# A change to a kernel

A Trainium2 kernel in raw Bass. Each change is traced through the code before it is run; then its result is given, and at the end why.

## The inputs

From the reference program:

~~~python
kernel_name = 'mk_adj_preln_d1_adj_r2_bc9330'
_drawn_inputs = setup_inputs
def setup_inputs(seed: int=0):
    np.random.seed(seed)
    _w = jnp.asarray
    def _rec_inputs():
        import jax
        import jax.numpy as jnp
        _gk = jax.random.key(seed)
        x = -0.0002928 + 1 * jax.random.normal(jax.random.fold_in(_gk, 1), (64, 128, 256), jnp.float32)
        _a = jax.random.bernoulli(jax.random.fold_in(_gk, 2), 0.125, (64, 128, 128))
        adj = _a.astype(jnp.int32)
        return (x, adj)
    x, adj = _rec_inputs()
    def _L0_gnn_setup():
        import jax, jax.numpy as jnp
        import numpy as np
        L = 3
        D = 256
        B, N = (8, 512)
        EPS = 1e-05
        def layernorm(x, gamma, beta):
            mu = jnp.mean(x, axis=-1, keepdims=True)
            var = jnp.var(x, axis=-1, keepdims=True)
            return (x - mu) * jax.lax.rsqrt(var + EPS) * gamma + beta
        key = jax.random.key(seed)
        ks = jax.random.split(key, 12)
        s = 1.0 / np.sqrt(D)
        node_features = jax.random.normal(ks[0], (B, N, D), dtype=jnp.float32)
        adjacency_matrix = jax.random.randint(ks[1], (B, N, N), 0, 2, dtype=jnp.int32)
        return {'node_features': node_features, 'adjacency_matrix': adjacency_matrix, 'attn_w': jax.random.normal(ks[2], (L, 2 * D), dtype=jnp.float32) * (1.0 / np.sqrt(2 * D)), 'attn_b': jax.random.normal(ks[3], (L,), dtype=jnp.float32) * 0.01, 'W1': jax.random.normal(ks[4], (L, D, 4 * D), dtype=jnp.float32) * s, 'b1': jnp.zeros((L, 4 * D), dtype=jnp.float32), 'W2': jax.random.normal(ks[5], (L, 4 * D, D), dtype=jnp.float32) * (1.0 / np.sqrt(4 * D)), 'b2': jnp.zeros((L, D), dtype=jnp.float32), 'g1': jnp.ones((L, D), dtype=jnp.float32), 'beta1': jnp.zeros((L, D), dtype=jnp.float32), 'g2': jnp.ones((L, D), dtype=jnp.float32), 'beta2': jnp.zeros((L, D), dtype=jnp.float32)}
    _L0_gnn_all = _L0_gnn_setup()
    _L0_gnn_in = {k: v for k, v in _L0_gnn_all.items() if k in ('attn_w', 'attn_b', 'W1', 'b1', 'W2', 'b2', 'g1', 'beta1', 'g2', 'beta2')}
    del _L0_gnn_all
    return {'x': x, 'adj': adj, 'L0_gnn_attn_w': _L0_gnn_in['attn_w'], 'L0_gnn_attn_b': _L0_gnn_in['attn_b'], 'L0_gnn_W1': _L0_gnn_in['W1'], 'L0_gnn_b1': _L0_gnn_in['b1'], 'L0_gnn_W2': _L0_gnn_in['W2'], 'L0_gnn_b2': _L0_gnn_in['b2'], 'L0_gnn_g1': _L0_gnn_in['g1'], 'L0_gnn_beta1': _L0_gnn_in['beta1'], 'L0_gnn_g2': _L0_gnn_in['g2'], 'L0_gnn_beta2': _L0_gnn_in['beta2']}
def setup_inputs(seed=0):
    import zlib
    import numpy as np
    out = dict(_drawn_inputs(seed))
    spreads = {'L0_gnn_b1': (0.0, 0.1),
     'L0_gnn_b2': (0.0, 0.1),
     'L0_gnn_g1': (1.0, 0.2),
     'L0_gnn_beta1': (0.0, 0.1),
     'L0_gnn_g2': (1.0, 0.2),
     'L0_gnn_beta2': (0.0, 0.1)}
    factors = {'L0_gnn_attn_b': 64.0}
    for name, (base, spread) in spreads.items():
        noise = np.random.default_rng([zlib.crc32(name.encode()), seed]).standard_normal(out[name].shape)
        drawn = base * np.exp(spread * noise) if base else spread * noise
        out[name] = jnp.asarray(drawn.astype(out[name].dtype))
    for name, factor in factors.items():
        out[name] = (out[name] * factor).astype(out[name].dtype)
    return out
~~~

## The kernel

This version passes the check below. Parts that the changes do not touch are left out, as marked.

~~~python
from contextlib import ExitStack
import concourse.bass as bass
from concourse import mybir
from concourse.alu_op_type import AluOpType as ALU
ACT = mybir.ActivationFunctionType
AX_X = mybir.AxisListType.X
F32 = mybir.dt.float32
F32R = mybir.dt.float32r
BF16 = mybir.dt.bfloat16
I32 = mybir.dt.int32
U8 = mybir.dt.uint8
P = 128
GPI = 4
TOK = GPI * P
EPS = 1e-5
SLOPE = 0.2
BIG = 3.0e38
POOL_CHUNKS = (0, 7)
LAG = 2
HEAD = 4
def gnn_kernel(nc, x, adj, attn_w, attn_b, W1, b1, W2, b2, g1, beta1, g2, beta2, out):
    B, N, D = x.shape
    L, _, HID = W1.shape
    assert N == P and D % P == 0 and HID % P == 0 and B % GPI == 0
    ITEMS = B // GPI
    KD = D // P
    KH = HID // P
    BANKS = GPI * D // 512
    PER = GPI // BANKS
    STEPS = L * ITEMS
    assert KH == 8 and ITEMS % 2 == 0 and BANKS == 2 and KD == 2 and GPI * P == 512
    with ExitStack() as ctx:
        def sb(name, shape, dt=F32):
            return ctx.enter_context(nc.sbuf_tensor(name, shape, dt))
        def ps(name, shape):
            return ctx.enter_context(nc.psum_tensor(name, shape, F32))
        def sem(name):
            return ctx.enter_context(nc.semaphore(name))
        xs = sb("xs", [P, ITEMS, GPI, D])
        masked = sb("masked", [P, ITEMS, GPI, P], U8)
# ... lines 41 to 46 left out
        W2raw = sb("W2raw", [P, KH, D])
        ab = sb("ab", [P, L])
        rows = sb("rows", [P, 2, 7, D])
        b1c = sb("b1c", [P, L, KH])
        g1c = sb("g1c", [P, L, KD])
        be1c = sb("be1c", [P, L, KD])
# ... lines 53 to 55 left out
        ssc = sb("ssc", [P, 2, GPI])
# ... lines 57 to 63 left out
        hres = [sb(f"hres{b}", [P, GPI, D]) for b in range(2)]
        hT = sb("hT", [P, KD, TOK])
        Hhi = [sb(f"Hhi{b}", [P, KD, TOK], F32R) for b in range(2)]
        Hlo = [sb(f"Hlo{b}", [P, KD, TOK], F32R) for b in range(2)]
        G = sb("G", [P, 2, TOK])
# ... lines 69 to 85 left out
        nmr1 = sb("nmr1", [P, GPI])
        mhalf = sb("mhalf", [P, GPI])
        mone = sb("mone", [P, GPI])
        epsc = sb("epsc", [P, GPI])
        warm = sb("warm", [P, GPI])
        U = ps("U", [P, 2, 512])
        F = ps("F", [P, 2, BANKS, 512])
        T = ps("T", [P, 2, 512])
        s_const = sem("s_const")
        s_const2 = sem("s_const2")
        s_rows = sem("s_rows")
        s_rows2 = sem("s_rows2")
        cb_ready = sem("cb_ready")
        s_w1raw = sem("s_w1raw")
        s_w2raw = sem("s_w2raw")
        s_x = [sem(f"s_x{n}") for n in range(HEAD)]
        s_xn = sem("s_xn")
        s_res = sem("s_res")
        s_adj = sem("s_adj")
# ... lines 105 to 116 left out
        big_ready = sem("big_ready")
# ... lines 118 to 120 left out
        sj_stored = sem("sj_stored")
        sj_loaded = sem("sj_loaded")
        t_ready = sem("t_ready")
# ... lines 124 to 129 left out
        r_done = sem("r_done")
# ... lines 131 to 133 left out
        n1_done = sem("n1_done")
        ht_psum = sem("ht_psum")
        h_act = sem("h_act")
        h_lo = sem("h_lo")
# ... lines 138 to 146 left out
        bn2 = sem("bn2")
        mv2_done = sem("mv2_done")
        f_free = sem("f_free")
        rs2_steps = sem("rs2_steps")
        x_done = sem("x_done")
        o_ready = sem("o_ready")
        x_g = x.rearrange("(i q) n d -> i n q d", q=GPI)
        out_g = out.rearrange("(i q) n d -> i n q d", q=GPI)
        adj_g = adj.rearrange("(i q) n m -> i n q m", q=GPI)
        CONSTS, CONSTS2, ROWS = 2, 3, 11
        G2, BE2, G1, CB, B2 = 2, 3, 4, 5, 6
        def row(l, j):
            return rows[:, l % 2, j, :]
        def row4(l, j):
            return rows[:, l % 2, j, :].unsqueeze(1).broadcast_to([P, GPI, D])
        sj_dram = nc.dram_tensor("sj_dram", [P, GPI], F32, kind="Internal").ap()
        def steps(engine, body):
            for l in range(L):
                head = 3 if l == 0 else 1
                tail = ITEMS - 5 if l == 0 else ITEMS - 3
                for i in range(head):
                    body(l, i, i % 2)
                with engine.Fori(0, (tail - head) // 2) as j:
                    body(l, 2 * j + head, 1)
                    body(l, 2 * j + head + 1, 0)
                for i in range(tail, ITEMS):
                    body(l, i, i % 2)
        def at(l, i, off):
            n = l * ITEMS + i + off
            if isinstance(n, int) and not 0 <= n < STEPS:
                return None
            return n
        def group(l, i, off):
            return (i + off) % ITEMS if isinstance(i, int) else i + off
        def layer(l, i, off):
            return (l * ITEMS + i + off) // ITEMS if isinstance(i, int) else l
        def input_group(l, i, off):
            return i + off if l == 0 and (not isinstance(i, int) or i + off < ITEMS) else None
        def last_of_layer(l, i):
            return isinstance(i, int) and i == ITEMS - 1 and l < L - 1
        def first_of_layer(l, i):
            return isinstance(i, int) and i == 0
        def after(engine, semaphore, value):
            if not isinstance(value, int) or value > 0:
                engine.wait_ge(semaphore, value)
        def wait_glo(engine, n, c):
            if c in POOL_CHUNKS:
                engine.wait_ge(glo_pool, 2 * n + POOL_CHUNKS.index(c) + 1)
            else:
                engine.wait_ge(glo_ready, (KH - 2) * n + c)
        block = ctx.enter_context(nc.Block())
        @block.sync
        def _(sp):
            def load_x(n):
                if isinstance(n, int):
                    sp.dma_start(xs[:, n, :, :], x_g[n, :, :, :]).then_inc(s_x[n], 16)
                else:
                    sp.wait_ge(s_xn, 16 * (n - HEAD))
                    sp.dma_start(xs[:, n, :, :], x_g[n, :, :, :]).then_inc(s_xn, 16)
            def load_adj(n):
                if not (isinstance(n, int) and n == 0):
                    sp.wait_ge(mask_done, n)
                sp.dma_start(adjin[:, :, :], adj_g[n, :, :, :]).then_inc(s_adj, 16)
            load_x(0)
            def load_aw(l, done):
                sp.dma_start(rows[:, l % 2, 0:2, :].rearrange("p a d -> p (a d)"),
                             attn_w[l].partition_broadcast(P)).then_inc(done, 16)
            def load_rows(l, done):
                for j, src in ((G2, g2), (BE2, beta2), (G1, g1), (CB, beta1), (B2, b2)):
                    sp.dma_start(row(l, j), src[l].partition_broadcast(P)).then_inc(done, 16)
            load_x(1)
            load_aw(0, s_const)
            sp.dma_start(ab[:, :], attn_b.partition_broadcast(P)).then_inc(s_const, 16)
            load_adj(0)
            sp.dma_start(W1raw[:, :, :], W1[0].rearrange("(k p) f -> p k f", p=P)).then_inc(s_w1raw, 16)
            load_x(2)
            load_adj(1)
            for dst, src in ((g1c, g1), (be1c, beta1), (b1c, b1)):
                sp.dma_start(dst[:, :, :], src.rearrange("l (k p) -> p l k", p=P),
                             allow_slow_non_contiguous=True).then_inc(s_const2, 16)
            load_x(3)
            sp.dma_start(W2raw[:, :, :], W2[0].rearrange("(c p) d -> p c d", p=P)).then_inc(s_w2raw, 16)
            load_rows(0, s_rows)
            load_aw(1, s_rows)
            load_rows(1, s_rows)
            load_adj(2)
            load_adj(3)
            with sp.Fori(HEAD, ITEMS) as n:
                load_x(n)
                load_adj(n)
            def load_weights(l):
                sp.wait_ge(w1_ready, KH * l)
                sp.wait_ge(w2_ready, KH * l)
                sp.dma_start(W1raw[:, :, :], W1[l].rearrange("(k p) f -> p k f", p=P)).then_inc(s_w1raw, 16)
                sp.dma_start(W2raw[:, :, :], W2[l].rearrange("(c p) d -> p c d", p=P)).then_inc(s_w2raw, 16)
            load_weights(1)
            sp.wait_ge(x_done, GPI * ITEMS)
            load_aw(2, s_rows2)
            load_rows(2, s_rows2)
            load_weights(2)
            sp.dma_start(xin[:, :, :], x_g[0, :, :, :]).then_inc(s_res, 16)
            with sp.Fori(0, ITEMS - 1) as g:
                sp.wait_ge(o_ready, g + 1)
                sp.dma_start(xin[:, :, :], x_g[g + 1, :, :, :]).then_inc(s_res, 16)
                sp.dma_start(out_g[g, :, :, :], xs[:, g, :, :]).then_inc(s_out, 16)
            for q in range(0, GPI, 2):
                sp.wait_ge(x_done, GPI * (STEPS - 1) + q + 1)
                sp.dma_start(out_g[ITEMS - 1, :, q, :], xs[:, ITEMS - 1, q, :]).then_inc(s_out, 16)
            sp.wait_ge(s_out, 16 * (ITEMS - 1 + GPI))
        @block.gpsimd
        def _(pool):
# ... lines 258 to 264 left out
            def rstd(n, mv, mv_done, ve, rs, steps_sem):
                pool.wait_ge(mv_done, GPI * (n + 1))
                if steps_sem is in_rs:
                    after(pool, x0_done, GPI * n)
                nc.gpsimd.tensor_tensor(ve[:, :], mv[:, :, 1], epsc[:, :], ALU.add).then_inc(steps_sem, 1)
                pool.wait_ge(steps_sem, 2 * n + 1)
                nc.gpsimd.tensor_tensor(rs[:, :], ve[:, :], mhalf[:, :], ALU.pow).then_inc(steps_sem, 1)
            def rstd1(n):
                pool.wait_ge(mv1_done, GPI * (n + 1))
                after(pool, n1_done, GPI * n)
                nc.gpsimd.tensor_tensor(ve1[:, :], mv1[:, :, 1], epsc[:, :], ALU.add).then_inc(rs1_steps, 1)
                nc.gpsimd.tensor_tensor(nm1[:, :], mv1[:, :, 0], mone[:, :], ALU.mult).then_inc(rs1_steps, 1)
                pool.wait_ge(rs1_steps, 4 * n + 2)
                nc.gpsimd.tensor_tensor(rs1[:, :], ve1[:, :], mhalf[:, :], ALU.pow).then_inc(rs1_steps, 1)
                pool.wait_ge(rs1_steps, 4 * n + 3)
                nc.gpsimd.tensor_tensor(nmr1[:, :], nm1[:, :], rs1[:, :], ALU.mult).then_inc(rs1_steps, 1)
            def split_h(n, p):
                after(pool, u_ready, KH * (n - 1))
                for k in range(KD):
                    pool.wait_ge(h_act, 2 * (KD * n + k) + 2)
                    nc.gpsimd.tensor_tensor(Hlo[p][:, k, :], hT[:, k, :], Hhi[p][:, k, :].bitcast(F32),
                                            ALU.subtract).then_inc(h_lo, 1)
            def split_g(n, c):
                pool.wait_ge(gelu_done, 2 * (KH * n + c) + 2)
                nc.gpsimd.tensor_tensor(Glo[c % 4][:, :], G[:, c % 2, :], Ghi[c % 4][:, :].bitcast(F32),
                                        ALU.subtract).then_inc(glo_pool, 1)
            rstd(0, mv0, in_mv, ve0, rs0, in_rs)
            rstd(1, mv0, in_mv, ve0, rs0, in_rs)
            rstd1(0)
            rstd(2, mv0, in_mv, ve0, rs0, in_rs)
            split_h(0, 0)
            rstd(3, mv0, in_mv, ve0, rs0, in_rs)
            def output(n, g):
                pool.wait_ge(x_done, GPI * (n + 1))
                pool.wait_ge(s_res, 16 * (g + 1))
                nc.gpsimd.tensor_tensor(xs[:, g, :, :], xs[:, g, :, :], xin[:, :, :], ALU.add).then_inc(o_ready, 1)
            def body(l, i, p):
                nxt, prev = at(l, i, 1), at(l, i, -1)
                split_g(at(l, i, 0), 0)
                if nxt is not None:
                    rstd1(nxt)
                if input_group(l, i, 4) is not None:
                    rstd(input_group(l, i, 4), mv0, in_mv, ve0, rs0, in_rs)
                if prev is not None:
                    rstd(prev, mv2, mv2_done, ve2, rs2, rs2_steps)
                if nxt is not None:
                    split_h(nxt, 1 - p)
                finished = prev is not None and layer(l, i, -1) == L - 1
                if finished and nxt is None:
                    output(prev, group(l, i, -1))
                split_g(at(l, i, 0), KH - 1)
                if finished and nxt is not None:
                    output(prev, group(l, i, -1))
            steps(pool, body)
            for b in range(BANKS):
                two = slice(b * PER, (b + 1) * PER)
                pool.wait_ge(mv2_done, GPI * (STEPS - 1) + (b + 1) * PER)
                nc.gpsimd.tensor_tensor(ve2[:, two], mv2[:, two, 1], epsc[:, two], ALU.add).then_inc(rs2_steps, 1)
                pool.wait_ge(rs2_steps, 2 * (STEPS - 1) + 2 * b + 1)
                nc.gpsimd.tensor_tensor(rs2[:, two], ve2[:, two], mhalf[:, two], ALU.pow).then_inc(rs2_steps, 1)
        @block.scalar
        def _(act):
            def features(n):
                act.wait_ge(in_nmr, n + 1)
                for q in range(GPI):
                    nc.scalar.activation(xs[:, n, q, :], xs[:, n, q, :], ACT.Relu, bias=nmr[:, q:q + 1],
                                         scale=rs0[:, q:q + 1]).then_inc(x0_done, 1)
            def exps(n):
                act.wait_ge(max_steps, 3 * (n + 1))
                after(act, et_ready, n)
                after(act, rden_ready, n)
                for q in range(GPI):
                    nc.scalar.activation(e[:, q, :], t[:, :, q], ACT.Exp, bias=negm[:, q:q + 1],
                                         accum_out=den[:, q:q + 1]).then_inc(exp_done, 1)
            def add_si(n, p):
                act.wait_ge(s_copied, n + 1)
                act.wait_ge(sj_loaded, 16 * (n - 1))
                for q in range(GPI):
                    nc.scalar.activation(t[:, :, q], t[:, :, q], ACT.Identity, bias=ssc[:, p, q:q + 1]).then_inc(t_ready, 1)
            def store_sj(n, g):
                act.wait_ge(dots_done, 2 * GPI * (n + 1))
                after(act, sj_loaded, 16 * (n - 2))
                nc.scalar.dma_start(sj_dram, sij[:, g, GPI:2 * GPI]).then_inc(sj_stored, 16)
            def load_sj(n):
                act.wait_ge(sj_stored, 16 * (n - 1))
                act.wait_ge(exp_done, GPI * n)
                nc.scalar.dma_start(t[:, :, :].rearrange("p j q -> p (j q)"),
                                    sj_dram.rearrange("j q -> (j q)").partition_broadcast(P)).then_inc(sj_loaded, 16)
            def copy_eT(n, rows_e=T):
                act.wait_ge(et_ready, n + 1)
                after(act, agg_ready, BANKS * n)
                nc.scalar.copy(eT[:, :, :], rows_e[:, 1, :].rearrange("p (q j) -> p q j", q=GPI)).then_inc(et_copied, 1)
            def normalise1(n, rt=r):
                act.wait_ge(rs1_steps, 4 * n + 4)
                for q in range(GPI):
                    nc.scalar.activation(rt[:, q, :], rt[:, q, :], ACT.Identity, bias=nmr1[:, q:q + 1],
                                         scale=rs1[:, q:q + 1]).then_inc(n1_done, 1)
            def affine_h(n, l, p, rows_h=T):
                after(act, h_lo, KD * n)
                after(act, u_ready, KH * (n - 1))
                for k in range(KD):
                    act.wait_ge(ht_psum, KD * n + k + 1)
                    for dst in (hT, Hhi[p]):
                        nc.scalar.activation(dst[:, k, :], rows_h[:, k, :], ACT.Identity, bias=be1c[:, l, k:k + 1],
                                             scale=g1c[:, l, k:k + 1]).then_inc(h_act, 1)
            def w1_hi_part(l, c0, c1):
                act.wait_ge(s_w1raw, 16 * (l + 1))
                if l:
                    act.wait_ge(u_ready, KH * (ITEMS * l - 1) + c1)
                cols = slice(c0 * P, c1 * P)
                nc.scalar.copy(W1hi[:, :, cols], W1raw[:, :, cols]).then_inc(w1_hi, c1 - c0)
            def w2_hi_part(l, c0, c1):
                act.wait_ge(s_w2raw, 16 * (l + 1))
                if l:
                    act.wait_ge(w2_done, KH * (ITEMS * l - 1) + c1)
                nc.scalar.copy(W2hi[:, c0:c1, :], W2raw[:, c0:c1, :]).then_inc(w2_hi, c1 - c0)
            def gelu(n, l, c):
                m = KH * n + c
                act.wait_ge(u_ready, m + 1)
                if c >= 2:
                    wait_glo(act, n, c - 2)
                elif not isinstance(n, int) or n > 0:
                    wait_glo(act, n - 1, KH + c - 2)
                nc.scalar.activation(G[:, c % 2, :], U[:, c % 2, :], ACT.Gelu, bias=b1c[:, l, c:c + 1]).then_inc(gelu_done, 1)
                after(act, w2_done, m - 3)
                nc.scalar.activation(Ghi[c % 4][:, :], U[:, c % 2, :], ACT.Gelu, bias=b1c[:, l, c:c + 1]).then_inc(gelu_done, 1)
            act.wait_ge(s_id, 3)
            nc.scalar.activation(warm[:, :], epsc[:, :], ACT.Exp)
            features(0)
            features(1)
            w1_hi_part(0, 0, KH)
            exps(0)
            copy_eT(0)
            exps(1)
            copy_eT(1, U)
            w2_hi_part(0, 0, 4)
            normalise1(0, xin)
            act.wait_ge(s_const2, 16 * CONSTS2)
            affine_h(0, 0, 0, F[:, 1, :, :])
            features(2)
            def body(l, i, p):
                n, nxt, far, last = at(l, i, 0), at(l, i, 1), at(l, i, 2), at(l, i, 3)
                for c in range(KH):
                    gelu(n, l, c)
                    start = l == 0 and isinstance(i, int) and i == 0
                    if c == 1 and start:
                        features(3)
                        store_sj(far, 2)
                        load_sj(far)
                    if c == 1:
                        if last_of_layer(l, i):
                            w1_hi_part(l + 1, 0, 2)
                        if first_of_layer(l, i):
                            w2_hi_part(l, 4, 5)
                    if c == 2 and nxt is not None:
                        normalise1(nxt)
                        if start:
                            add_si(far, 0)
                    if c == 3:
                        if last is not None:
                            store_sj(last, group(l, i, 3))
                        if nxt is not None:
                            affine_h(nxt, layer(l, i, 1), 1 - p)
                    if c == 4:
                        if start:
                            exps(far)
                        if last is not None:
                            load_sj(last)
                        if input_group(l, i, 4) is not None:
                            features(input_group(l, i, 4))
                    if c == 5:
                        if last is not None:
                            add_si(last, 1 - p)
                        if last_of_layer(l, i):
                            w1_hi_part(l + 1, 2, 5)
                        if first_of_layer(l, i):
                            w2_hi_part(l, 5, KH)
                    if c == 6:
                        if far is not None:
                            copy_eT(far)
                        if last_of_layer(l, i):
                            w1_hi_part(l + 1, 5, 7)
                    if c == KH - 1:
                        if last is not None:
                            exps(last)
                        if last_of_layer(l, i):
                            w1_hi_part(l + 1, 7, KH)
                            w2_hi_part(l + 1, 0, 4)
            steps(act, body)
            for q in range(1, GPI, 2):
                act.wait_ge(x_done, GPI * (STEPS - 1) + q + 1)
                nc.scalar.dma_start(out_g[ITEMS - 1, :, q, :], xs[:, ITEMS - 1, q, :]).then_inc(s_out, 16)
        @block.vector
        def _(dve):
            dve.wait_ge(s_id, 5)
            def dots(m, g, l, qs=range(GPI)):
                if l:
                    dve.wait_ge(x_done, GPI * (m - ITEMS + 1))
                if l == 2:
                    dve.wait_ge(s_rows2, 16 * 6)
                for q in qs:
                    if l == 0:
                        dve.wait_ge(x0_done, GPI * m + q + 1)
                    for a in range(2):
                        k = 2 * q + a
                        if k >= 2:
                            dve.wait_ge(dots_done, 2 * GPI * m + k - 1)
                        nc.vector.scalar_tensor_tensor(
                            out=junk[:, k % 2, :], in0=xs[:, g, q, :], scalar=1.0, in1=row(l, a), op0=ALU.mult,
                            op1=ALU.mult, accum_out=sij[:, g, a * GPI + q:a * GPI + q + 1]).then_inc(dots_done, 1)
            def statistics0(n):
                if isinstance(n, int) and n < HEAD:
                    dve.wait_ge(s_x[n], 16)
                    after(dve, in_mv, GPI * n)
                else:
                    dve.wait_ge(s_xn, 16 * (n - HEAD + 1))
                for q in range(GPI):
                    nc.vector.bn_stats(st0[:, q, :], xs[:, n, q, :]).then_inc(in_bn, 1)
            def aggregate0(n):
                for q in range(GPI):
                    nc.vector.bn_aggr(mv0[:, q, :], st0[:, q, :]).then_inc(in_mv, 1)
            def minus_mean(n):
                dve.wait_ge(in_rs, 2 * n + 2)
                nc.vector.scalar_tensor_tensor(out=nmr[:, :], in0=mv0[:, :, 0], scalar=-1.0, in1=rs0[:, :],
                                               op0=ALU.mult, op1=ALU.mult).then_inc(in_nmr, 1)
            def mask(n):
                dve.wait_ge(s_adj, 16 * (n + 1))
                nc.vector.scalar_tensor_tensor(
                    out=masked[:, n, :, :], in0=adjin[:, :, :], scalar=-1.0,
                    in1=ident[:, :].unsqueeze(1).broadcast_to([P, GPI, P]), op0=ALU.mult,
                    op1=ALU.is_ge).then_inc(mask_done, 1)
            def copy_s(n, g, p, l):
                dve.wait_ge(dots_done, 2 * GPI * (n + 1))
                after(dve, t_ready, GPI * (n - 1))
                nc.vector.tensor_scalar(ssc[:, p, :], sij[:, g, 0:GPI], ab[:, l:l + 1], None, ALU.add).then_inc(s_copied, 1)
            def big_mask(n):
                dve.wait_ge(mask_done, n + 1)
                nc.vector.tensor_scalar(hres[n][:, :, 0:P], masked[:, n, :, :], -BIG, None, ALU.mult).then_inc(big_ready, 1)
            def scores(n, rows_s):
                dve.wait_ge(s_copied, n + 1)
                dve.wait_ge(big_ready, n + 1)
                dve.wait_ge(sjb_ready, n + 1)
                after(dve, exp_done, GPI * n)
                for q in range(GPI):
                    nc.vector.scalar_tensor_tensor(
                        out=t[:, :, q], in0=rows_s[:, 0, q * P:(q + 1) * P], scalar=ssc[:, n, q:q + 1],
                        in1=hres[n][:, q, 0:P], op0=ALU.add, op1=ALU.add).then_inc(t_ready, 1)
                dve.wait_ge(t_ready, GPI * (n + 1))
                leaky(n, 2)
                maximum(n)
            def mask_scores(n, g, l):
                if l == 0:
                    dve.wait_ge(mask_done, n + 1)
                dve.wait_ge(t_ready, GPI * (n + 1))
                nc.vector.scalar_tensor_tensor(out=t[:, :, :], in0=masked[:, g, :, :].rearrange("p q j -> p j q"),
                                               scalar=-BIG, in1=t[:, :, :], op0=ALU.mult,
                                               op1=ALU.add).then_inc(max_steps, 1)
            def leaky(n, count):
                nc.vector.scalar_tensor_tensor(out=t[:, :, :], in0=t[:, :, :], scalar=SLOPE, in1=t[:, :, :],
                                               op0=ALU.mult, op1=ALU.max).then_inc(max_steps, count)
            def maximum(n):
                dve.wait_ge(max_steps, 3 * n + 2)
                nc.vector.tensor_reduce(negm[:, :], t[:, :, :].rearrange("p j q -> p q j"), AX_X, ALU.max,
                                        negate=True).then_inc(max_steps, 1)
            def leaky_max(n):
                dve.wait_ge(max_steps, 3 * n + 1)
                leaky(n, 1)
                maximum(n)
            def reciprocal(n):
                dve.wait_ge(exp_done, GPI * (n + 1))
                nc.vector.reciprocal(rden[:, :], den[:, :]).then_inc(rden_ready, 1)
# ... lines 536 to 545 left out
            def statistics1(n, rt=r):
                for q in range(GPI):
                    dve.wait_ge(r_done, GPI * n + q + 1)
                    nc.vector.bn_stats(st1[:, q, :], rt[:, q, :]).then_inc(bn1, 1)
            def aggregate1(n):
                for q in range(GPI):
                    nc.vector.bn_aggr(mv1[:, q, :], st1[:, q, :]).then_inc(mv1_done, 1)
            def split_g(n, c):
                m = KH * n + c
                dve.wait_ge(gelu_done, 2 * m + 2)
                nc.vector.tensor_tensor(Glo[c % 4][:, :], G[:, c % 2, :], Ghi[c % 4][:, :].bitcast(F32),
                                        ALU.subtract).then_inc(glo_ready, 1)
            def add_rows(l):
                nc.vector.tensor_tensor(row(l, CB), row(l, CB), row(l, B2), ALU.add).then_inc(cb_ready, 1)
            def h_rows(n, p, l, rt=r):
                dve.wait_ge(n1_done, GPI * (n + 1))
                after(dve, x2_done, n - 1)
                nc.vector.tensor_tensor(hres[p][:, :, :], rt[:, :, :], row4(l, G1), ALU.mult).then_inc(hres_steps, 1)
                dve.wait_ge(hres_steps, 2 * n + 1)
                nc.vector.tensor_tensor(hres[p][:, :, :], hres[p][:, :, :], row4(l, CB), ALU.add).then_inc(hres_steps, 1)
            def f_of(p, q):
                return F[:, p, q // PER, (q % PER) * D:(q % PER + 1) * D]
            def residual2(n, p):
                dve.wait_ge(hres_steps, 2 * (n + 1))
                dve.wait_ge(w2_done, KH * (n + 1))
                nc.vector.tensor_tensor(F[:, p, :, :], F[:, p, :, :],
                                        hres[p][:, :, :].rearrange("p (b q) d -> p b (q d)", q=PER), ALU.add).then_inc(x2_done, 1)
            def statistics2(n, p):
                dve.wait_ge(x2_done, n + 1)
                for q in range(GPI):
                    nc.vector.bn_stats(st2[:, q, :], f_of(p, q)).then_inc(bn2, 1)
            def aggregate2(n):
                for q in range(GPI):
                    nc.vector.bn_aggr(mv2[:, q, :], st2[:, q, :]).then_inc(mv2_done, 1)
            def centre2(n, g, p, l):
                for q in range(GPI):
                    dve.wait_ge(mv2_done, GPI * n + q + 1)
                    nc.vector.scalar_tensor_tensor(out=xs[:, g, q, :], in0=f_of(p, q), scalar=mv2[:, q, 0:1],
                                                   in1=row(l, G2), op0=ALU.subtract, op1=ALU.mult).then_inc(f_free, 1)
            def finish2(n, g, l):
                dve.wait_ge(rs2_steps, 2 * n + 2)
                for q in range(GPI):
                    dve.wait_ge(f_free, GPI * n + q + 1)
                    nc.vector.scalar_tensor_tensor(out=xs[:, g, q, :], in0=xs[:, g, q, :], scalar=rs2[:, q:q + 1],
                                                   in1=row(l, BE2), op0=ALU.mult, op1=ALU.add).then_inc(x_done, 1)
            def w1_lo(l, c0, c1):
                dve.wait_ge(w1_hi, KH * l + c1)
                cols = slice(c0 * P, c1 * P)
                nc.vector.tensor_tensor(W1lo[:, :, cols], W1raw[:, :, cols], W1hi[:, :, cols].bitcast(F32),
                                        ALU.subtract).then_inc(w1_ready, c1 - c0)
            def w2_lo(l, c0, c1):
                dve.wait_ge(w2_hi, KH * l + c1)
                nc.vector.tensor_tensor(W2lo[:, c0:c1, :], W2raw[:, c0:c1, :], W2hi[:, c0:c1, :].bitcast(F32),
                                        ALU.subtract).then_inc(w2_ready, c1 - c0)
            def input_moments(n):
                statistics0(n)
                dve.wait_ge(in_bn, GPI * (n + 1))
                aggregate0(n)
# ... lines 604 to 608 left out
            aggregate0(1)
            dve.wait_ge(s_const, 16 * CONSTS)
            dots(0, 0, 0, range(2))
            minus_mean(1)
# ... lines 613 to 625 left out
            dve.wait_ge(bn1, GPI)
            aggregate1(0)
            w1_lo(0, 0, 2)
            statistics0(2)
            w1_lo(0, 2, 4)
            dve.wait_ge(in_bn, GPI * 3)
            aggregate0(2)
            w1_lo(0, 4, KH)
            mask(2)
            statistics0(3)
            minus_mean(2)
            dve.wait_ge(in_bn, GPI * 4)
            dve.wait_ge(in_nmr, 3)
            aggregate0(3)
            reciprocal(1)
            residual(1, 1)
            dve.wait_ge(mv1_done, GPI)
            statistics1(1)
            dve.wait_ge(bn1, GPI * 2)
            dve.wait_ge(rs1_steps, 2)
# ... lines 646 to 651 left out
            def body(l, i, p):
# ... lines 653 to 655 left out
                for c in range(KH):
# ... lines 657 to 662 left out
                    if c == 0:
# ... lines 664 to 667 left out
                        if first_of_layer(l, i) and not start:
                            w1_lo(l, 7, KH)
                        if last is not None and not start:
                            dots(last, group(l, i, 3), layer(l, i, 3), range(1))
                        if nxt is not None and not start:
                            aggregate1(nxt)
                        if last is not None and not start:
                            dots(last, group(l, i, 3), layer(l, i, 3), range(1, GPI))
                        if first_of_layer(l, i):
                            w2_lo(l, 2 if start else 0, 4)
                    if c == 1:
                        if start:
                            dots(last, group(l, i, 3), layer(l, i, 3))
                        if new is not None:
                            statistics0(new)
                        if prev is not None:
                            residual2(prev, 1 - p)
                    if c == 2:
                        if new is not None:
                            aggregate0(new)
                        if prev is not None:
                            statistics2(prev, 1 - p)
# ... lines 690 to 692 left out
                            w2_lo(l, 4, 5)
                        if new is not None:
                            minus_mean(new)
                    if c == 3:
                        if prev is not None:
                            aggregate2(prev)
                        if l == 1 and isinstance(i, int) and i == ITEMS - 1:
                            dve.wait_ge(cb_ready, L)
                        if start:
                            mask_scores(far, group(l, i, 2), 0)
                            leaky_max(far)
                            dve.wait_ge(s_rows, 16 * ROWS)
                            add_rows(0)
                            add_rows(1)
                            dve.wait_ge(cb_ready, 2)
                            h_rows(n, p, l, xin)
                        if nxt is not None:
                            h_rows(nxt, 1 - p, layer(l, i, 1))
                        if last is not None:
                            copy_s(last, group(l, i, 3), 1 - p, layer(l, i, 3))
# ... lines 713 to 729 left out
                        if start:
                            reciprocal(far)
                        if last is not None:
                            leaky_max(last)
                        if l == 1 and isinstance(i, int) and i == ITEMS - 2:
                            add_rows(2)
                    if c == KH - 1:
                        if last_of_layer(l, i):
                            w1_lo(l + 1, 5, 7)
            steps(dve, body)
            last = STEPS - 1
            dve.wait_ge(s_res, 16 * ITEMS)
            nc.vector.tensor_tensor(xin[:, :, :], xin[:, :, :],
                                    row4(L - 1, BE2), ALU.add).then_inc(xb_ready, 1)
            lp = last % 2
            dve.wait_ge(hres_steps, 2 * STEPS)
            for b in range(BANKS):
                dve.wait_ge(half_done, b + 1)
                nc.vector.tensor_tensor(F[:, lp, b, :], F[:, lp, b, :],
                                        hres[lp][:, b * PER:(b + 1) * PER, :].rearrange("p q d -> p (q d)"),
                                        ALU.add).then_inc(x2_done, 1)
                dve.wait_ge(x2_done, last + b + 1)
                for q in range(b * PER, (b + 1) * PER):
# ... lines 753 to 757 left out
            for b in range(BANKS):
                for q in range(b * PER, (b + 1) * PER):
                    dve.wait_ge(mv2_done, GPI * last + q + 1)
                    nc.vector.scalar_tensor_tensor(out=xs[:, ITEMS - 1, q, :], in0=f_of(lp, q), scalar=mv2[:, q, 0:1],
                                                   in1=row(L - 1, G2), op0=ALU.subtract, op1=ALU.mult).then_inc(f_free, 1)
                dve.wait_ge(rs2_steps, 2 * last + 2 * b + 2)
                for q in range(b * PER, (b + 1) * PER):
# ... lines 765 to 769 left out
        def _(pe):
            def sj_rows(n, rows_s):
                pe.wait_ge(dots_done, 2 * GPI * (n + 1))
                for q in range(GPI):
                    last = nc.tensor.transpose(rows_s[:, 0, q * P:(q + 1) * P],
                                               sij[:, n, GPI + q:GPI + q + 1].to_broadcast([P, P]), ident[:, :])
                last.then_inc(sjb_ready, 1)
            def transpose_e(n, rows_e=T):
                pe.wait_ge(exp_done, GPI * (n + 1))
                if rows_e is T:
                    after(pe, h_act, 2 * KD * n)
                for q in range(GPI):
                    last = nc.tensor.transpose(rows_e[:, 1, q * P:(q + 1) * P], e[:, q, :], ident[:, :])
                last.then_inc(et_ready, 1)
            def aggregate(n, g):
                pe.wait_ge(et_copied, n + 1)
                for q in range(GPI):
                    last = nc.tensor.matmul(T[:, q // PER, (q % PER) * D:(q % PER + 1) * D], eT[:, q, :],
                                            xs[:, g, q, :], start=True, stop=True, skip_group_check=True)
                    if q % PER == PER - 1:
                        last.then_inc(agg_ready, 1)
            def transpose_h(n, rows_h=T, rt=r):
                pe.wait_ge(n1_done, GPI * (n + 1))
                for k in range(KD):
                    for q in range(GPI):
                        last = nc.tensor.transpose(rows_h[:, k, q * P:(q + 1) * P], rt[:, q, k * P:(k + 1) * P], ident[:, :])
                    last.then_inc(ht_psum, 1)
            def w1(n, p, l, c, first):
                m = KH * n + c
                if first:
                    pe.wait_ge(w1_ready, KH * l + c + 1)
                if c == 0:
                    pe.wait_ge(h_act, 2 * KD * (n + 1))
                after(pe, gelu_done, 2 * (m - 1))
                cols = slice(c * P, (c + 1) * P)
                pairs = [(w, h, k) for w, h in ((W1hi, Hhi[p]), (W1lo, Hhi[p]), (W1hi, Hlo[p])) for k in range(KD)]
                for at_, (w, h, k) in enumerate(pairs):
                    if c == 0 and h is Hlo[p]:
                        pe.wait_ge(h_lo, KD * n + k + 1)
                    last = nc.tensor.matmul(U[:, c % 2, :], w[:, k, cols], h[:, k, :],
                                            start=(at_ == 0), stop=(at_ == len(pairs) - 1))
                last.then_inc(u_ready, 1)
            def w2(n, p, l, c, first):
                m = KH * n + c
                if first:
                    pe.wait_ge(w2_ready, KH * l + (c + 1 if c < KH - LAG - 1 else KH))
                if c == 0:
                    after(pe, f_free, GPI * (n - 1))
                pe.wait_ge(gelu_done, 2 * m + 2)
                wait_glo(pe, n, c)
                for b in range(BANKS):
                    last = w2_bank(p, c, b)
                last.then_inc(w2_done, 1)
            def w2_bank(p, c, b):
# ... lines 824 to 831 left out
                return last
            pe.wait_ge(s_id, 5)
            def keep_busy(count):
                for at_ in range(count):
                    nc.tensor.transpose(F[:, 0, 0, (at_ % GPI) * P:(at_ % GPI + 1) * P], ident[:, :], ident[:, :])
# ... lines 837 to 839 left out
            sj_rows(1, U)
            pe.wait_ge(t_ready, GPI)
            aggregate(0, 0)
            keep_busy(16)
            transpose_e(1, U)
            pe.wait_ge(r_done, GPI)
            aggregate(1, 1)
            keep_busy(16)
            transpose_h(0, F[:, 1, :, :], xin)
            def body(l, i, p):
                n, nxt, far, prev = at(l, i, 0), at(l, i, 1), at(l, i, 2), at(l, i, -1)
                first = isinstance(i, int) and i == 0
                for c in range(KH):
                    w1(n, p, l, c, first)
                    if c == 6 and far is not None:
                        transpose_e(far)
                    if c == KH - 1 and far is not None:
                        aggregate(far, group(l, i, 2))
                    if c >= LAG:
                        w2(n, p, l, c - LAG, first)
                    elif prev is not None:
                        w2(prev, 1 - p, layer(l, i, -1), KH - LAG + c, False)
                    if c == 3 and nxt is not None:
                        transpose_h(nxt)
            steps(pe, body)
            last_n = STEPS - 1
            for b in range(BANKS):
                for c in range(KH - LAG, KH):
                    if b == 0:
                        pe.wait_ge(gelu_done, 2 * (KH * last_n + c) + 2)
                        wait_glo(pe, last_n, c)
                    last = w2_bank(last_n % 2, c, b)
                last.then_inc(half_done, 1)
_INS = ['x', 'adj', 'L0_gnn_attn_w', 'L0_gnn_attn_b', 'L0_gnn_W1', 'L0_gnn_b1', 'L0_gnn_W2', 'L0_gnn_b2',
        'L0_gnn_g1', 'L0_gnn_beta1', 'L0_gnn_g2', 'L0_gnn_beta2']
_OUTS = [((64, 128, 256), 'float32')]
def kernel(**inputs):
# ... lines 877 to 882 left out
    for name in _INS:
        a = _np.ascontiguousarray(inputs[name])
        arrays[f"in_{name}_dram"] = a
        args.append(nc.dram_tensor(f"in_{name}_dram", a.shape, _mybir.dt.from_np(a.dtype), kind="ExternalInput").ap())
    for i, (shape, dtype) in enumerate(_OUTS):
        dt = _mybir.dt.from_np(_np.dtype(dtype))
        args.append(nc.dram_tensor(f"out_{i}_dram", shape, dt, kind="ExternalOutput").ap())
# ... lines 890 to 893 left out
~~~

## The check

Each version is built for the chip and then run in the instruction-level simulator with its race detector on. The run must end, and the outputs must be finite and agree with the reference within bounds. A version can fail by a data race, a semaphore race, a deadlock, NaN or inf, wrong values, a read of memory that it has not written, or a refusal by the build. The simulator fills memory that was never written with NaN and refuses most reads of bytes that still belong to an earlier tile.

## Change 1, to the kernel above

~~~diff
--- before.py
+++ after.py
@@ -92,6 +92,8 @@
         F = ps("F", [P, 2, BANKS, 512])
         T = ps("T", [P, 2, 512])
         s_const = sem("s_const")
+        s_ab = sem("s_ab")
+        ht_first = sem("ht_first")
         s_const2 = sem("s_const2")
         s_rows = sem("s_rows")
         s_rows2 = sem("s_rows2")
@@ -153,7 +155,7 @@
         x_g = x.rearrange("(i q) n d -> i n q d", q=GPI)
         out_g = out.rearrange("(i q) n d -> i n q d", q=GPI)
         adj_g = adj.rearrange("(i q) n m -> i n q m", q=GPI)
-        CONSTS, CONSTS2, ROWS = 2, 3, 11
+        CONSTS, CONSTS2, ROWS = 1, 3, 11
         G2, BE2, G1, CB, B2 = 2, 3, 4, 5, 6
         def row(l, j):
             return rows[:, l % 2, j, :]
@@ -216,16 +218,16 @@
                     sp.dma_start(row(l, j), src[l].partition_broadcast(P)).then_inc(done, 16)
             load_x(1)
             load_aw(0, s_const)
-            sp.dma_start(ab[:, :], attn_b.partition_broadcast(P)).then_inc(s_const, 16)
             load_adj(0)
+            sp.dma_start(ab[:, :], attn_b.partition_broadcast(P)).then_inc(s_ab, 16)
             sp.dma_start(W1raw[:, :, :], W1[0].rearrange("(k p) f -> p k f", p=P)).then_inc(s_w1raw, 16)
+            sp.dma_start(W2raw[:, :, :], W2[0].rearrange("(c p) d -> p c d", p=P)).then_inc(s_w2raw, 16)
             load_x(2)
             load_adj(1)
             for dst, src in ((g1c, g1), (be1c, beta1), (b1c, b1)):
                 sp.dma_start(dst[:, :, :], src.rearrange("l (k p) -> p l k", p=P),
                              allow_slow_non_contiguous=True).then_inc(s_const2, 16)
             load_x(3)
-            sp.dma_start(W2raw[:, :, :], W2[0].rearrange("(c p) d -> p c d", p=P)).then_inc(s_w2raw, 16)
             load_rows(0, s_rows)
             load_aw(1, s_rows)
             load_rows(1, s_rows)
@@ -292,7 +294,6 @@
             rstd(1, mv0, in_mv, ve0, rs0, in_rs)
             rstd1(0)
             rstd(2, mv0, in_mv, ve0, rs0, in_rs)
-            split_h(0, 0)
             rstd(3, mv0, in_mv, ve0, rs0, in_rs)
             def output(n, g):
                 pool.wait_ge(x_done, GPI * (n + 1))
@@ -338,15 +339,15 @@
                                          accum_out=den[:, q:q + 1]).then_inc(exp_done, 1)
             def add_si(n, p):
                 act.wait_ge(s_copied, n + 1)
-                act.wait_ge(sj_loaded, 16 * (n - 1))
+                act.wait_ge(sj_loaded, 16 * (n - 2))
                 for q in range(GPI):
                     nc.scalar.activation(t[:, :, q], t[:, :, q], ACT.Identity, bias=ssc[:, p, q:q + 1]).then_inc(t_ready, 1)
             def store_sj(n, g):
                 act.wait_ge(dots_done, 2 * GPI * (n + 1))
-                after(act, sj_loaded, 16 * (n - 2))
+                after(act, sj_loaded, 16 * (n - 3))
                 nc.scalar.dma_start(sj_dram, sij[:, g, GPI:2 * GPI]).then_inc(sj_stored, 16)
             def load_sj(n):
-                act.wait_ge(sj_stored, 16 * (n - 1))
+                act.wait_ge(sj_stored, 16 * (n - 2))
                 act.wait_ge(exp_done, GPI * n)
                 nc.scalar.dma_start(t[:, :, :].rearrange("p j q -> p (j q)"),
                                     sj_dram.rearrange("j q -> (j q)").partition_broadcast(P)).then_inc(sj_loaded, 16)
@@ -395,12 +396,18 @@
             w1_hi_part(0, 0, KH)
             exps(0)
             copy_eT(0)
+            w2_hi_part(0, 0, KH)
             exps(1)
             copy_eT(1, U)
-            w2_hi_part(0, 0, 4)
+            nc.scalar.activation(warm[:, :], epsc[:, :], ACT.Gelu)
             normalise1(0, xin)
             act.wait_ge(s_const2, 16 * CONSTS2)
-            affine_h(0, 0, 0, F[:, 1, :, :])
+            for k in range(KD):
+                act.wait_ge(ht_psum, k + 1)
+                if k:
+                    act.wait_ge(ht_first, 1)
+                nc.scalar.activation(Hhi[0][:, k, :], F[:, 1, k, :], ACT.Identity, bias=be1c[:, 0, k:k + 1],
+                                     scale=g1c[:, 0, k:k + 1]).then_inc(h_act, 2)
             features(2)
             def body(l, i, p):
                 n, nxt, far, last = at(l, i, 0), at(l, i, 1), at(l, i, 2), at(l, i, 3)
@@ -409,17 +416,13 @@
                     start = l == 0 and isinstance(i, int) and i == 0
                     if c == 1 and start:
                         features(3)
-                        store_sj(far, 2)
-                        load_sj(far)
                     if c == 1:
                         if last_of_layer(l, i):
                             w1_hi_part(l + 1, 0, 2)
-                        if first_of_layer(l, i):
+                        if first_of_layer(l, i) and not start:
                             w2_hi_part(l, 4, 5)
                     if c == 2 and nxt is not None:
                         normalise1(nxt)
-                        if start:
-                            add_si(far, 0)
                     if c == 3:
                         if last is not None:
                             store_sj(last, group(l, i, 3))
@@ -437,19 +440,19 @@
                             add_si(last, 1 - p)
                         if last_of_layer(l, i):
                             w1_hi_part(l + 1, 2, 5)
-                        if first_of_layer(l, i):
+                        if first_of_layer(l, i) and not start:
                             w2_hi_part(l, 5, KH)
                     if c == 6:
                         if far is not None:
                             copy_eT(far)
                         if last_of_layer(l, i):
                             w1_hi_part(l + 1, 5, 7)
+                            w2_hi_part(l + 1, 0, 4)
                     if c == KH - 1:
                         if last is not None:
                             exps(last)
                         if last_of_layer(l, i):
                             w1_hi_part(l + 1, 7, KH)
-                            w2_hi_part(l + 1, 0, 4)
             steps(act, body)
             for q in range(1, GPI, 2):
                 act.wait_ge(x_done, GPI * (STEPS - 1) + q + 1)
@@ -494,12 +497,14 @@
                     in1=ident[:, :].unsqueeze(1).broadcast_to([P, GPI, P]), op0=ALU.mult,
                     op1=ALU.is_ge).then_inc(mask_done, 1)
             def copy_s(n, g, p, l):
+                if isinstance(n, int) and n == 0:
+                    dve.wait_ge(s_ab, 16)
                 dve.wait_ge(dots_done, 2 * GPI * (n + 1))
                 after(dve, t_ready, GPI * (n - 1))
                 nc.vector.tensor_scalar(ssc[:, p, :], sij[:, g, 0:GPI], ab[:, l:l + 1], None, ALU.add).then_inc(s_copied, 1)
             def big_mask(n):
                 dve.wait_ge(mask_done, n + 1)
-                nc.vector.tensor_scalar(hres[n][:, :, 0:P], masked[:, n, :, :], -BIG, None, ALU.mult).then_inc(big_ready, 1)
+                nc.vector.tensor_scalar(hres[n % 2][:, :, 0:P], masked[:, n, :, :], -BIG, None, ALU.mult).then_inc(big_ready, 1)
             def scores(n, rows_s):
                 dve.wait_ge(s_copied, n + 1)
                 dve.wait_ge(big_ready, n + 1)
@@ -507,8 +512,8 @@
                 after(dve, exp_done, GPI * n)
                 for q in range(GPI):
                     nc.vector.scalar_tensor_tensor(
-                        out=t[:, :, q], in0=rows_s[:, 0, q * P:(q + 1) * P], scalar=ssc[:, n, q:q + 1],
-                        in1=hres[n][:, q, 0:P], op0=ALU.add, op1=ALU.add).then_inc(t_ready, 1)
+                        out=t[:, :, q], in0=rows_s[:, 0, q * P:(q + 1) * P], scalar=ssc[:, n % 2, q:q + 1],
+                        in1=hres[n % 2][:, q, 0:P], op0=ALU.add, op1=ALU.add).then_inc(t_ready, 1)
                 dve.wait_ge(t_ready, GPI * (n + 1))
                 leaky(n, 2)
                 maximum(n)
@@ -588,6 +593,18 @@
                     dve.wait_ge(f_free, GPI * n + q + 1)
                     nc.vector.scalar_tensor_tensor(out=xs[:, g, q, :], in0=xs[:, g, q, :], scalar=rs2[:, q:q + 1],
                                                    in1=row(l, BE2), op0=ALU.mult, op1=ALU.add).then_inc(x_done, 1)
+            def first_h():
+                for k, done in ((1, 0), (0, 1)):
+                    dve.wait_ge(ht_psum, k + 1)
+                    if done:
+                        dve.wait_ge(h_act, 2)
+                    nc.vector.tensor_scalar(hT[:, k, :], F[:, 1, k, :], g1c[:, 0, k:k + 1], be1c[:, 0, k:k + 1],
+                                            ALU.mult, ALU.add).then_inc(ht_first, 1)
+                dve.wait_ge(ht_first, 2)
+                dve.wait_ge(h_act, 2 * KD)
+                for k in range(KD):
+                    nc.vector.tensor_tensor(Hlo[0][:, k, :], hT[:, k, :], Hhi[0][:, k, :].bitcast(F32),
+                                            ALU.subtract).then_inc(h_lo, 1)
             def w1_lo(l, c0, c1):
                 dve.wait_ge(w1_hi, KH * l + c1)
                 cols = slice(c0 * P, c1 * P)
@@ -632,8 +649,11 @@
             aggregate0(2)
             w1_lo(0, 4, KH)
             mask(2)
+            big_mask(2)
+            minus_mean(2)
+            dve.wait_ge(s_const2, 16 * CONSTS2)
+            first_h()
             statistics0(3)
-            minus_mean(2)
             dve.wait_ge(in_bn, GPI * 4)
             dve.wait_ge(in_nmr, 3)
             aggregate0(3)
@@ -674,9 +694,10 @@
                         if last is not None and not start:
                             dots(last, group(l, i, 3), layer(l, i, 3), range(1, GPI))
                         if first_of_layer(l, i):
-                            w2_lo(l, 2 if start else 0, 4)
+                            w2_lo(l, 2, 4)
                     if c == 1:
                         if start:
+                            scores(far, T)
                             dots(last, group(l, i, 3), layer(l, i, 3))
                         if new is not None:
                             statistics0(new)
@@ -699,8 +720,6 @@
                         if l == 1 and isinstance(i, int) and i == ITEMS - 1:
                             dve.wait_ge(cb_ready, L)
                         if start:
-                            mask_scores(far, group(l, i, 2), 0)
-                            leaky_max(far)
                             dve.wait_ge(s_rows, 16 * ROWS)
                             add_rows(0)
                             add_rows(1)
@@ -736,6 +755,7 @@
                     if c == KH - 1:
                         if last_of_layer(l, i):
                             w1_lo(l + 1, 5, 7)
+                            w2_lo(l + 1, 0, 2)
             steps(dve, body)
             last = STEPS - 1
             dve.wait_ge(s_res, 16 * ITEMS)
@@ -851,6 +871,9 @@
                 first = isinstance(i, int) and i == 0
                 for c in range(KH):
                     w1(n, p, l, c, first)
+                    if c == LAG and l == 0 and isinstance(i, int) and i == 0:
+                        pe.wait_ge(r_done, GPI * 2)
+                        sj_rows(far, T)
                     if c == 6 and far is not None:
                         transpose_e(far)
                     if c == KH - 1 and far is not None:
@@ -860,6 +883,8 @@
                     elif prev is not None:
                         w2(prev, 1 - p, layer(l, i, -1), KH - LAG + c, False)
                     if c == 3 and nxt is not None:
+                        if l == 0 and isinstance(i, int) and i == 0:
+                            pe.wait_ge(t_ready, GPI * 3)
                         transpose_h(nxt)
             steps(pe, body)
             last_n = STEPS - 1
~~~

### Trace

1. Hunks in order.
 - Semaphores `s_ab`, `ht_first` added.
 - `CONSTS` 2 to 1.
 - SP: `ab` load now signals `s_ab`; the first `W2raw` load moves earlier.
 - Pool: `split_h(0, 0)` dropped.
 - Act: `sj_loaded`/`sj_stored` targets lowered by 16; all of W2hi layer 0 built in the prologue; a Gelu on `warm`; `affine_h(0)` becomes Hhi only, with `h_act` +2; store, load and `add_si` for group 2 dropped; `w2_hi_part(l+1,0,4)` moves from c=7 to c=6.
 - DVE: `s_ab` wait; `n % 2` indices; `first_h`; `big_mask(2)`; `scores(far, T)`; `mask_scores`/`leaky_max` for group 2 dropped; `w2_lo(l+1,0,2)` moved to the previous layer's last c=7.
 - PE: `sj_rows(far, T)` at c=2; a wait `t_ready` >= 12 before `transpose_h(1)`.

2. Constants. `s_const` now receives one DMA, `load_aw(0, s_const)`, and `dve.wait_ge(s_const, 16 * CONSTS)` asks 16. The Trainium skill (DMA: Bandwidth & Descriptors) says that only the full 16 means all data landed; one DMA per semaphore satisfies that. `ab` is read only in `copy_s`. The call with integer n=0 waits `s_ab` 16, and later calls follow on the same queue. Closed.

3. W2 layer 0. `w2_hi_part(0, 0, KH)` waits `s_w2raw` 16, and the moved load on SP has no wait in front that depends on Act. `w2_hi` reaches 8 at once; the DVE waits (2, 4, 5, 8) are all met. Layer 0's pieces (4,5) and (5,8) on Act are skipped by `not start`, so `w2_hi` is 8 and not 12. For l=1, `w2_hi_part(1,0,4)` gives 12, then 13, then 16. Closed.

4. Does `w2_hi_part(l+1,0,4)` at c=6 overwrite weights in use? For l+1=1 it waits `w2_done` >= 8*15+4 = 124: group 15, chunks 0 to 3. PE does chunk 3 at its c=5, before `w1(15,6)`, whose `u_ready` Act's gelu 6 already needed. No cycle, and chunks 0 to 3 have no later reader in layer 0. `w2_lo(l+1,0,2)` waits `w2_hi` 8+2, which follows that wait, so `W2lo` chunks 0 and 1 are also free. `W2raw` for the layer arrives under `s_w2raw` 32. At the next group 0, `w2_lo(l, 2, 4)` adds the rest: `w2_ready` goes 10, 12. Layer 0 used `(2,4)` before as well, since `start` chose 2. Closed.

5. `first_h`. Does it share a bank with Act? Act k=0 reads `F[:, 1, 0, :]` after `ht_psum` 1, while PE writes `F[:, 1, 1, :]`, another bank. DVE starts with k=1 after `ht_psum` 2. Act k=1 waits `ht_first` 1, set by DVE's end of k=1; DVE k=0 waits `h_act` 2, set by Act's end of k=0. PSUM — Partial Sum Buffer in the Trainium skill forbids two engines on one bank × quadrant at once; here the banks are swapped under two semaphores. Each side's first access needs nothing from the other, so no deadlock.

6. Operands of `first_h`: one PSUM tensor input, two fp32 pointer scalars of one dtype, SBUF output. Legal. `g1c`, `be1c` are covered by `dve.wait_ge(s_const2, 16 * CONSTS2)`. `hT` is read after `ht_first` 2, `Hhi[0]` after `h_act` 4. PE's `h_lo` waits 1 and 2 match k=0, 1.

7. `h_lo` now has two incrementing engines. Pool's first is `split_h(1)`, needing `h_act` 6; Act's `affine_h(1)` first waits `h_lo` >= 2. So Pool's increments come after both of DVE's. The same wait frees `hT` for Act. `h_act` is 2, 4, then 5, 6: consistent with `2 * (KD * n + k) + 2` = 6. F[:,1] is next written by `w2(1, ...)`, which needs gelu of group 1, hence `h_act` 8, hence `h_lo` 2, hence DVE's reads of F done. Closed.

8. Prologue cycle? `first_h` sits before `reciprocal(1)` and `residual(1, 1)`. PE reaches `transpose_h(0)` after `aggregate(1, 1)`, needing `et_copied` 2 and `r_done` 4, then `n1_done` 4. Those need `exps(1)` (`rden_ready` 1 only), `aggregate1(0)` and Pool's `rstd1(0)`. None needs `rden_ready` 2 or `r_done` 8. `minus_mean(2)` needs `in_rs` 6, from `in_mv` 12 and `x0_done` 8: both earlier. `features(2)` then has `in_nmr` 3, and `rstd(3)` gets `x0_done` 12. Closed.

9. `warm` is written twice on Act without a direct wait. ScalarE is strict FIFO in the Trainium skill's words (TensorE page), and a chain from `features` (`x0_done`) through dots and scores to Act's `max_steps` wait lies between. Nobody reads it. Low risk.

10. `big_mask(2)` writes `hres[0]`. Last reader `scores(0)`: DVE waited `t_ready` 4 inside it. Next overwriter is `h_rows(0, p, l, xin)` at c=3, after `scores(2)` at c=1, which waits `t_ready` 12. `mask(2)` stands just before, and `mask_done` 3 is waited. Closed.

11. `scores(2, T)` waits `s_copied` 3, `sjb_ready` 3, `exp_done` 8. The calls `copy_s(2, ...)` and `dots(2, ...)` are in left-out lines. `dots(3)` at c=1 has waits of at least 25 on `dots_done`, so `dots(2)` precedes it; the old `mask_scores(2)` needed `s_copied` 3 before c=3. The only hidden place between is the three lines before `w2_lo(l, 4, 5)`, which is not shown; the rest lies ahead of c=1.

12. PE side. At c=2 PE has issued w1 chunks 0 to 2, needing `gelu_done` 2, then `r_done` 8 from `residual(1,1)` in the prologue. T bank 0 is free by that. `scores` reads it, and `pe.wait_ge(t_ready, GPI * 3)` holds `transpose_h(1)`. Between `sj_rows` and that wait, `w2(0,1)` needs `glo_ready` 1, which DVE can deliver before or after `scores`, since `scores` needs only the earlier `sj_rows`. `features(3)` needs `minus_mean(3)`, which precedes c=1 because `dots(3)` needed `x0_done` 16. No cycle.

13. Counts for group 2: `t_ready` +4 by DVE to 12; `max_steps` 2+1 to 9, as `exps(2)` asks. `add_si(3)` increments after `s_copied` 4, which follows DVE's `t_ready` 12 wait, so the two incrementers are ordered. `ssc[:, 2 % 2]` is slot 0, the slot the old `add_si(far, 0)` read; `copy_s(4)` refills it after `t_ready` 12.

14. sj traffic now starts at n=3. `store_sj(3)`: no `sj_loaded` wait; `load_sj(3)`: `sj_stored` 16; `add_si(3)`: `sj_loaded` 16. n=4: store waits `sj_loaded` 16, load waits `sj_stored` 32. n=47: 704, 720, 720, with 45 transfers in all. `load_sj(3)` overwrites `t` after `exp_done` 12, and `exps(2)` at c=4 precedes it. Matches.

15. Values: the masked score is the same sum as in groups 0 and 1. `hT` by multiply then add differs by a rounding only, and Hlo takes the remainder. No NaN source appears.

16. Weighing: no fault in printed lines. The riskiest new access is PE's `sj_rows(far, T)` into T bank 0, closed by `pe.wait_ge(r_done, GPI * 2)` before and `pe.wait_ge(t_ready, GPI * 3)` after. What remains open is the unseen position of `copy_s(2)` and the twice-written `warm`. The forecast is a pass.

Verdict before the run: it passes the check (chance of passing: 87 in 100).

### Result

The version passed the check. It also gave the right result on a Trainium2 chip.

## Why change 1 passed

A near version failed with a data race:

~~~text
PsumBankConflict: PSUM bank conflict (core 0): PE WRITE(T) and the earlier DVE READ(T) both use PSUM bank 6, partitions 0-31, and nothing orders them: the earlier instruction is DVE instruction #122 and engine PE is only synchronized with DVE instructions through #118.
[cut]
~~~

From that version to this one:

~~~diff
--- before.py
+++ after.py
@@ -884,4 +884,6 @@
                         w2(prev, 1 - p, layer(l, i, -1), KH - LAG + c, False)
                     if c == 3 and nxt is not None:
+                        if l == 0 and isinstance(i, int) and i == 0:
+                            pe.wait_ge(t_ready, GPI * 3)
                         transpose_h(nxt)
             steps(pe, body)
~~~

The easiest place to break is PSUM `T[:, 0]`. At c == 2 of the first body, PE's `sj_rows(far, T)` writes group 2's rows there, and DVE's `scores(far, T)` reads them four times. At c == 3 PE overwrites the same bank with `transpose_h(1)`.

The waits inside `transpose_h(1)` ask `n1_done` 8, which concerns group 1 and not these reads. `pe.wait_ge(t_ready, GPI * 3)` keeps it right. `t_ready` holds 8 after groups 0 and 1, and only the four PSUM-reading instructions of `scores(2)` take it to 12. `add_si(3)`, the next incrementer, needs `s_copied` 4, which DVE gives after those scores.

The near version lacks exactly this wait. Its message reports PE WRITE(T) against DVE READ(T) in PSUM bank 6, with PE synchronized only through DVE #118 and the read being #122. In order of allocation U takes banks 0 and 1, F 2 to 5, T 6 and 7, so bank 6 is `T[:, 0]`. The pair is likely `transpose_h(1)` and a read in `scores(2)`, since the message does not name the calls.

The deciding rule is in the message and the PSUM skill page: two engines must be ordered on one bank and quadrant. Before the change group 2 went through `sj_dram`, so DVE did not read this bank for its scores.

The trace in hindsight. The forecast was right. Step 12 decided it: `r_done` 8 frees T before `sj_rows(2)`, and `t_ready` 12 holds `transpose_h(1)`. The near run confirms that the second wait is needed.

Step 11 is false where it says "The only hidden place between is the three lines before `w2_lo(l, 4, 5)`": the omitted lines at the head of `for c in range(KH)` also run at c = 2. Its placing of `copy_s(2)` ahead of c = 1 rested on left-out lines; `dots(2)` ahead of `scores(2)` does follow from the printed `dots_done` waits of `dots(3)`, which stands directly after `scores(far, T)`. The pass settles that doubt, since `scores(2)` waits `s_copied` 3. It also settles the step 9 doubt over `warm` for the checker.

The recounts of 124, 25, 9, 704, 720 and 45 transfers hold.

To carry over. When a change sends a group through a PSUM bank that another engine then reads, find the next write to that bank and check that the waits before it cover those very reads, as `t_ready` 12 does here; here the wait on group 1's progress, `n1_done` 8, does not order them.
